# A change to a kernel

A Trainium2 kernel in Tile for eight cores. Each change is traced through the code before it is run; then its result is given, and at the end why.

## The reference

~~~python
import numpy as np
import jax
import jax.numpy as jnp
def _softmax(x, axis=-1):
    return jax.nn.softmax(x, axis=axis)
def _gelu(x):
    return jax.nn.gelu(x, approximate=True)
def _silu(x):
    return jax.nn.silu(x)
def _sigmoid(x):
    return jax.nn.sigmoid(x)
def _layernorm(x, axis=-1, eps=1e-05):
    m = jnp.mean(x, axis=axis, keepdims=True)
    v = jnp.var(x, axis=axis, keepdims=True)
    return (x - m) / jnp.sqrt(v + eps)
def _scatter_add(tgt, idx, src, axis=0):
    return tgt.at[idx].add(src)
def _segment_sum(src, seg, n):
    return jax.ops.segment_sum(src, seg, n)
kernel_name = 'mk_adj_resnorm_d2_adj_r2_7d6f2f'
def setup_float32(seed: int=0):
    np.random.seed(seed)
    _w = jnp.asarray
    def _rec_inputs():
        import jax
        import jax.numpy as jnp
        _gk = jax.random.key(0)
        x = -0.0002928 + 1 * jax.random.normal(jax.random.fold_in(_gk, 1), (2048, 512), jnp.float32)
        _a = jax.random.bernoulli(jax.random.fold_in(_gk, 2), 0.000976562, (2048, 2048))
        _a = jnp.logical_or(_a, jnp.swapaxes(_a, -1, -2))
        _a = jnp.logical_or(_a, jnp.eye(2048, dtype=bool))
        _af = _a.astype(jnp.float32)
        adj = _af
        return (x, adj)
    x, adj = _rec_inputs()
    def _L0_gnn_setup():
        import jax, jax.numpy as jnp
        import numpy as np
        N = 2048
        D_IN = 512
        H = 16
        DH = D_IN // H
        ALPHA = 0.2
        MASK_VAL = -65500.0
        key = jax.random.key(0)
        ks = jax.random.split(key, 7)
        x = jax.random.normal(ks[0], (N, D_IN), dtype=jnp.float32)
        adj = jax.random.randint(ks[1], (N, N), 0, 2).astype(jnp.float32)
        s = 1.0 / np.sqrt(D_IN)
        W_seq = jax.random.normal(ks[2], (D_IN, D_IN), dtype=jnp.float32) * s
        a1 = jax.random.normal(ks[3], (DH,), dtype=jnp.float32) / np.sqrt(DH)
        a2 = jax.random.normal(ks[4], (DH,), dtype=jnp.float32) / np.sqrt(DH)
        W_out = jax.random.normal(ks[5], (D_IN, D_IN), dtype=jnp.float32) * s
        b_out = jax.random.normal(ks[6], (D_IN,), dtype=jnp.float32) * 0.01
        return {'x': x, 'adj': adj, 'W_seq': W_seq, 'a1': a1, 'a2': a2, 'W_out': W_out, 'b_out': b_out}
    _L0_gnn_all = _L0_gnn_setup()
    _L0_gnn_in = {k: v for k, v in _L0_gnn_all.items() if k in ('W_seq', 'a1', 'a2', 'W_out', 'b_out')}
    del _L0_gnn_all
    def _L1_gnn_setup():
        import jax, jax.numpy as jnp
        import numpy as np
        ALPHA = 0.2
        NEG = -9000000000000000.0
        N, NFEAT, NHID, NHEADS = (2048, 512, 64, 8)
        EMB = NHID * NHEADS
        key = jax.random.key(0)
        ks = jax.random.split(key, 16)
        x = jax.random.normal(ks[0], (N, NFEAT), dtype=jnp.float32)
        adj = (jax.random.uniform(ks[1], (N, N)) < 0.01).astype(jnp.float32)
        adj = jnp.maximum(adj, jnp.eye(N, dtype=jnp.float32))
        s = 0.05
        W = jax.random.normal(ks[2], (NHEADS, NFEAT, NHID), dtype=jnp.float32) * s
        a1 = jax.random.normal(ks[3], (NHEADS, NHID), dtype=jnp.float32) * s
        a2 = jax.random.normal(ks[4], (NHEADS, NHID), dtype=jnp.float32) * s
        W1 = jax.random.normal(ks[5], (EMB // 2, EMB), dtype=jnp.float32) * s
        b1 = jnp.zeros((EMB // 2,), dtype=jnp.float32)
        W2 = jax.random.normal(ks[6], (NFEAT // 4, EMB // 2), dtype=jnp.float32) * s
        b2 = jnp.zeros((NFEAT // 4,), dtype=jnp.float32)
        W3 = jax.random.normal(ks[7], (NFEAT // 2, NFEAT // 4), dtype=jnp.float32) * s
        b3 = jnp.zeros((NFEAT // 2,), dtype=jnp.float32)
        W4 = jax.random.normal(ks[8], (NFEAT, NFEAT // 2), dtype=jnp.float32) * s
        b4 = jnp.zeros((NFEAT,), dtype=jnp.float32)
        return {'x': x, 'adj': adj, 'W': W, 'a1': a1, 'a2': a2, 'W1': W1, 'b1': b1, 'W2': W2, 'b2': b2, 'W3': W3, 'b3': b3, 'W4': W4, 'b4': b4}
    _L1_gnn_all = _L1_gnn_setup()
    _L1_gnn_in = {k: v for k, v in _L1_gnn_all.items() if k in ('W', 'a1', 'a2', 'W1', 'b1', 'W2', 'b2', 'W3', 'b3', 'W4', 'b4')}
    del _L1_gnn_all
    return {'x': x, 'adj': adj, 'L0_gnn_W_seq': _L0_gnn_in['W_seq'], 'L0_gnn_a1': _L0_gnn_in['a1'], 'L0_gnn_a2': _L0_gnn_in['a2'], 'L0_gnn_W_out': _L0_gnn_in['W_out'], 'L0_gnn_b_out': _L0_gnn_in['b_out'], 'L1_gnn_W': _L1_gnn_in['W'], 'L1_gnn_a1': _L1_gnn_in['a1'], 'L1_gnn_a2': _L1_gnn_in['a2'], 'L1_gnn_W1': _L1_gnn_in['W1'], 'L1_gnn_b1': _L1_gnn_in['b1'], 'L1_gnn_W2': _L1_gnn_in['W2'], 'L1_gnn_b2': _L1_gnn_in['b2'], 'L1_gnn_W3': _L1_gnn_in['W3'], 'L1_gnn_b3': _L1_gnn_in['b3'], 'L1_gnn_W4': _L1_gnn_in['W4'], 'L1_gnn_b4': _L1_gnn_in['b4']}
def reference_float32(x, adj, L0_gnn_W_seq, L0_gnn_a1, L0_gnn_a2, L0_gnn_W_out, L0_gnn_b_out, L1_gnn_W, L1_gnn_a1, L1_gnn_a2, L1_gnn_W1, L1_gnn_b1, L1_gnn_W2, L1_gnn_b2, L1_gnn_W3, L1_gnn_b3, L1_gnn_W4, L1_gnn_b4):
    import jax
    import jax.numpy as jnp
    def _L0_gnn_ref(x, adj, W_seq, a1, a2, W_out, b_out):
        import jax, jax.numpy as jnp
        import numpy as np
        N = 2048
        D_IN = 512
        H = 16
        DH = D_IN // H
        ALPHA = 0.2
        MASK_VAL = -65500.0
        seq = (x @ W_seq).reshape(N, H, DH)
        score1 = jnp.einsum('nhd,d->hn', seq, a1)
        score2 = jnp.einsum('nhd,d->hn', seq, a2)
        scores = score1[:, :, None] + score2[:, None, :]
        scores = jax.nn.leaky_relu(scores, negative_slope=ALPHA)
        scores = scores + (1.0 - adj)[None, :, :] * MASK_VAL
        attn = jax.nn.softmax(scores, axis=-1)
        hidden = jnp.einsum('hij,jhd->ihd', attn, seq).reshape(N, D_IN)
        hidden = hidden @ W_out + b_out
        return jax.nn.elu(hidden)
    def _L1_gnn_ref(x, adj, W, a1, a2, W1, b1, W2, b2, W3, b3, W4, b4):
        import jax, jax.numpy as jnp
        import numpy as np
        ALPHA = 0.2
        NEG = -9000000000000000.0
        N, NFEAT, NHID, NHEADS = (2048, 512, 64, 8)
        EMB = NHID * NHEADS
        Wh = jnp.einsum('nf,hfd->hnd', x, W)
        e_src = jnp.einsum('hnd,hd->hn', Wh, a1)
        e_dst = jnp.einsum('hnd,hd->hn', Wh, a2)
        e = jax.nn.leaky_relu(e_src[:, :, None] + e_dst[:, None, :], ALPHA)
        e = jnp.where(adj[None] > 0, e, NEG)
        att = jax.nn.softmax(e, axis=-1)
        h = jnp.einsum('hnm,hmd->hnd', att, Wh)
        h = jax.nn.elu(h)
        enc = jnp.transpose(h, (1, 0, 2)).reshape(x.shape[0], -1)
        out = jax.nn.relu(enc @ W1.T + b1)
        out = jax.nn.relu(out @ W2.T + b2)
        out = jax.nn.relu(out @ W3.T + b3)
        out = out @ W4.T + b4
        return out
    x = _layernorm(x + _L0_gnn_ref(x, adj, L0_gnn_W_seq, L0_gnn_a1, L0_gnn_a2, L0_gnn_W_out, L0_gnn_b_out), axis=-1)
    x = _layernorm(x + _L1_gnn_ref(x, adj, L1_gnn_W, L1_gnn_a1, L1_gnn_a2, L1_gnn_W1, L1_gnn_b1, L1_gnn_W2, L1_gnn_b2, L1_gnn_W3, L1_gnn_b3, L1_gnn_W4, L1_gnn_b4), axis=-1)
    return x
_drawn_inputs = setup_float32
def setup_float32(seed=0):
    import zlib
    import numpy as np
    out = dict(_drawn_inputs(seed))
    spreads = {'L1_gnn_b1': (0.0, 0.67),
     'L1_gnn_b2': (0.0, 0.347),
     'L1_gnn_b3': (0.0, 0.1),
     'L1_gnn_b4': (0.0, 0.1)}
    factors = {'L0_gnn_b_out': 6.994, 'L1_gnn_a1': 23.466, 'L1_gnn_a2': 3.733}
    for name, (base, spread) in spreads.items():
        noise = np.random.default_rng([zlib.crc32(name.encode()), seed]).standard_normal(out[name].shape)
        drawn = base * np.exp(spread * noise) if base else spread * noise
        out[name] = jnp.asarray(drawn.astype(out[name].dtype))
    for name, factor in factors.items():
        out[name] = (out[name] * factor).astype(out[name].dtype)
    return out
def setup_inputs():
    return {k: jnp.asarray(v).astype(jnp.bfloat16) for k, v in setup_float32(0).items()}
def reference(**inputs):
    out = reference_float32(**{k: v.astype(jnp.float32) for k, v in inputs.items()})
    return jax.tree.map(lambda v: v.astype(jnp.bfloat16), out)
~~~

## The kernel

This version passes the check below.

~~~python
import contextlib
import concourse.bass as bass
import concourse.tile as tile
from concourse import mybir
from concourse.masks import make_identity
from concourse.kernels.custom_comms.mesh import tile_mesh_alltoall_device
from concourse.kernels.custom_comms.subchip_allgather import get_dma_mask_from_physical
from concourse.libnrt import PhysicalAddress
from concourse.replica_groups import logical_to_physical_core_id
BF = mybir.dt.bfloat16
F32 = mybir.dt.float32
A = mybir.AluOpType
AF = mybir.ActivationFunctionType
COMPUTE = {
    mybir.EngineType.PE, mybir.EngineType.DVE, mybir.EngineType.Activation, mybir.EngineType.Pool,
}
GROUPS = [list(range(8))]
N = 2048
D = 512
NT = N // 128
CLAMP = 40.0
EPS = 1e-5
PLAN0 = (
    "D4 D2 A0 M4 D5 P2 E4 A1 D6 M5 A3 M6 E5 M1 E6 P0 A7 E2 D11 E1 D10 M11 A12 M7 "
    "E11 A8 P3 M12 E0 E7 D9 A14 E12 M8 M9 E8 A17 P10 E3 D16 D20 E9 A13 M16 M17 E16 A15 M13 "
    "P14 E17 E10 M20 E13 A18 D21 E20 D22 A19 M18 P15 E14 M21 E18 A24 M19 E21 M22 A29 E19 D25 P24 E22 "
    "E15 D23 A26 M29 M23 E29 A30 M26 E23 P25 E24 A27 D31 E26 M30 M31 A28 E30 M27 E31 E25 M28 E27 E28 "
)
PLAN1 = (
    "A1 D0 D8 D4 A2 M8 P0 M1 E8 A3 M2 E1 M4 E2 A7 D9 P3 E4 D10 E0 A6 M7 M10 E7 "
    "A12 M6 E10 P9 E3 D5 A13 E6 M12 D11 A14 E12 M13 P5 E9 M11 E13 M14 E11 D15 E14 M15 E5 E15 "
)
def input_shard_spec():
    return {"x": (("core_a", "core_b", "hbm"), None)}
def kernel(tc, ins, outs):
    nc = tc.nc
    out = outs[0]
    with (
        tc.sbuf_pool(name="const", bufs=1) as cp,
        tc.sbuf_pool(name="work", bufs=1) as wp,
        tc.sbuf_pool(name="ring", bufs=4) as rp,
        tc.psum_pool(name="acc", bufs=1) as ap_,
        tc.psum_pool(name="ps", bufs=4) as pp,
    ):
        ident = cp.tile([128, 128], BF, name="ident")
        x_sb = cp.tile([128, 2, D], BF, name="x_sb")
        w0 = cp.tile([128, 4, D], BF, name="w0")
        wo = cp.tile([128, 4, D], BF, name="wo")
        w1g = cp.tile([128, 4, 8, 64], BF, name="w1g")
        m1t = cp.tile([128, 4, 256], BF, name="m1t")
        m2t = cp.tile([128, 2, 128], BF, name="m2t")
        m3t = cp.tile([128, 1, 256], BF, name="m3t")
        m4t = cp.tile([128, 2, 512], BF, name="m4t")
        adjT = cp.tile([128, NT, N], BF, name="adjT")
        av1 = cp.tile([128, 2, 4], BF, name="av1")
        bo = cp.tile([1, D], BF, name="bo")
        b4 = cp.tile([1, D], BF, name="b4")
        b123 = cp.tile([128, 5], BF, name="b123")
        bias = cp.tile([128, 5], F32, name="bias")
        ones = cp.tile([1, 128], BF, name="ones")
        col1 = cp.tile([128, 1], BF, name="col1")
        wz = cp.tile([128, 512], BF, name="wz")
        nc.vector.memset(wz[:], 0.0)
        make_identity(nc, ident[:])
        nc.vector.memset(ones[:], 1.0)
        nc.vector.memset(col1[:], 1.0)
        def warm(n, after=None):
            src = wz[:] if after is None else after
            t = pp.tile([128, 512], F32, name="warm", tag="warm", bufs=1)
            for _ in range(n):
                nc.tensor.matmul(t[:], lhsT=wz[:, 0:128], rhs=src, start=True, stop=True, skip_group_check=True)
        warm(8)
        nc.scalar.preload_act_table_set("natural_log_exp_and_others")
        nc.scalar.dma_start(w0[:], ins["L0_gnn_W_seq"][:, :].rearrange("(k p) f -> p k f", p=128))
        def adj_load(j0, j1):
            nc.sync.dma_start_transpose(adjT[:, j0:j1, :], ins["adj"][:, j0 * 128 : j1 * 128])
        def late_loads():
            for kt in range(4):
                nc.sync.dma_start(
                    w1g[:, kt], ins["L1_gnn_W"][:, kt * 128 : kt * 128 + 128, :].rearrange("h p d -> p h d")
                )
            nc.sync.dma_start(wo[:], ins["L0_gnn_W_out"][:, :].rearrange("(k p) f -> p k f", p=128))
            with nc.allow_non_contiguous_dma(reason="small vectors"):
                for i, nm in enumerate(("L1_gnn_a1", "L1_gnn_a2")):
                    nc.sync.dma_start(av1[:, i], ins[nm][:, :].flatten().rearrange("(q p) -> p q", p=128))
                nc.sync.dma_start(b123[:, 0:2], ins["L1_gnn_b1"][:].rearrange("(m p) -> p m", p=128))
                nc.sync.dma_start(b123[:, 2:3], ins["L1_gnn_b2"][:].unsqueeze(1))
                nc.sync.dma_start(b123[:, 3:5], ins["L1_gnn_b3"][:].rearrange("(m p) -> p m", p=128))
            nc.sync.dma_start(bo[:], ins["L0_gnn_b_out"][:].unsqueeze(0))
            nc.sync.dma_start(b4[:], ins["L1_gnn_b4"][:].unsqueeze(0))
        ab0 = cp.tile([128, 4, 32], BF, name="ab0")
        ab1 = cp.tile([128, 4, 16], BF, name="ab1")
        sel = cp.tile([128, 2, 128], BF, name="sel")
        epsc = cp.tile([128, 1], F32, name="epsc")
        nc.vector.memset(sel[:], 0.0)
        for i in range(2):
            for g in range(4):
                o = (g // 2) * 4 + 2 * i + g % 2
                nc.vector.memset(sel[32 * g : 32 * g + 32, i, o : o + 121 : 40], 1.0)
        nc.vector.memset(ab1[:], 0.0)
        nc.vector.memset(epsc[:], EPS)
        f1 = ab1[:].rearrange("p a b -> p (a b)")
        def early_vectors(arow):
            arep = cp.tile([1, 2, 4, 32], BF, name="arep")
            nc.vector.tensor_copy(arep[:], arow[:].unsqueeze(2).to_broadcast([1, 2, 4, 32]))
            ac = pp.tile([128, 2], F32, name="ac", tag="ps")
            for i in range(2):
                nc.tensor.matmul(
                    ac[:, i : i + 1], lhsT=arep[:, i].rearrange("p a b -> p (a b)"), rhs=ones[:, 0:1],
                    start=True, stop=True,
                )
            acs = cp.tile([128, 2], F32, name="acs")
            nc.vector.tensor_copy(acs[:], ac[:])
            t0 = cp.tile([128, 128], BF, name="abt")
            nc.vector.tensor_scalar(t0[:], sel[:, 0, :], acs[:, 0:1], None, A.mult)
            nc.vector.scalar_tensor_tensor(
                ab0[:].rearrange("p a b -> p (a b)"), sel[:, 1, :], acs[:, 1:2], t0[:], A.mult, A.add
            )
        def late_vectors():
            nc.vector.tensor_copy(bias[:], b123[:])
            for i in range(2):
                for g in range(2):
                    o = 2 * g + i
                    nc.vector.tensor_copy(f1[64 * g : 64 * g + 64, o : o + 61 : 20], av1[64 * g : 64 * g + 64, i, :])
        def transpose_weight(w, name):
            wT = wp.tile([128, 4, D], BF, name=name + "T", tag="wT")
            for q in range(4):
                t = pp.tile([128, 4, 128], BF, name="tp", tag="ps")
                for kt in range(4):
                    nc.tensor.transpose(t[:, kt, :], w[:, kt, q * 128 : q * 128 + 128], ident[:])
                cpy = nc.vector.tensor_copy if q % 2 == 0 else nc.scalar.copy
                cpy(wT[:, q, :], t[:].rearrange("p a b -> p (a b)"))
            return wT
        def fold(wT, ab, ncol, name):
            ps = pp.tile([128, 4, ncol], F32, name="fold", tag="ps")
            for kt in range(4):
                for q in range(4):
                    nc.tensor.matmul(
                        ps[:, kt, :], lhsT=wT[:, q, kt * 128 : kt * 128 + 128], rhs=ab[:, q, :],
                        start=(q == 0), stop=(q == 3),
                    )
            wa = cp.tile([128, 4, ncol], BF, name=name + "A")
            nc.vector.tensor_copy(wa[:], ps[:])
            return wa
        def transpose_rows(src, name, evac=None):
            dst = wp.tile([128, 4, 2, 128], BF, name=name, tag="tr", bufs=2)
            for rb in range(2):
                t = pp.tile([128, 4, 128], BF, name="tp", tag="ps")
                for k in range(4):
                    nc.tensor.transpose(t[:, k, :], src(rb, k), ident[:])
                if evac is not None:
                    evac(dst[:, :, rb, :], t[:])
                elif rb == 0:
                    nc.vector.tensor_copy(dst[:, :, rb, :], t[:])
                else:
                    nc.scalar.copy(dst[:, :, rb, :], t[:])
            return dst
        def project(xT, w, get_wa, nh, name):
            width = 32 + 2 * nh
            snd = wp.tile([128, 8, 2, width], F32, name=name + "snd", tag="snd")
            rcv = cp.tile([128, 8, 2, width], F32, name=name + "rcv")
            sb = snd[:].rearrange("p s b w -> p (s b w)").bitcast(BF).rearrange("p (s b w) -> p s b w", s=8, b=2)
            wa = None
            for rb in range(2):
                ps = pp.tile([128, D], F32, name="proj", tag="ps")
                for k in range(4):
                    nc.tensor.matmul(ps[:], lhsT=xT[:, k, rb, :], rhs=w[:, k, :], start=(k == 0), stop=(k == 3))
                v = ps[:].rearrange("p (s c) -> p s c", s=8)
                if rb == 0:
                    nc.vector.tensor_copy(sb[:, :, rb, 0:64], v)
                    wa = get_wa()
                else:
                    nc.scalar.copy(sb[:, :, rb, 0:64], v)
            ss = pp.tile([128, 2, 8, 2 * nh], F32, name="score", tag="ps")
            for rb in range(2):
                for k in range(4):
                    nc.tensor.matmul(ss[:, rb], lhsT=xT[:, k, rb, :], rhs=wa[:, k, :], start=(k == 0), stop=(k == 3))
            nc.vector.tensor_copy(snd[:, :, :, 32:].rearrange("p s b w -> p b s w"), ss[:])
            tile_mesh_alltoall_device(
                tc,
                rcv[:].rearrange("p r b w -> p r (b w)"),
                snd[:].rearrange("p r b w -> p r (b w)"),
                replica_groups=GROUPS,
            )
            return rcv, sb
        def out_of_range(s2, nh, name):
            mx = wp.tile([128, 2], F32, name=name + "mx")
            bad = wp.tile([128, 1], BF, name=name + "bad")
            cnt = wp.tile([1, 1], mybir.dt.int32, name=name + "cnt")
            s2v = s2.rearrange("p j h -> p h j")
            nc.vector.tensor_reduce(mx[:, 0:1], s2v, mybir.AxisListType.XY, A.max)
            nc.vector.tensor_reduce(mx[:, 1:2], s2v, mybir.AxisListType.XY, A.min)
            nc.vector.tensor_scalar(mx[:, 1:2], mx[:, 1:2], -1.0, mx[:, 0:1], A.mult, A.max)
            nc.vector.tensor_scalar(bad[:], mx[:, 0:1], mx[:, 1:2], CLAMP, A.max, A.is_gt)
            t = pp.tile([1, 1], F32, name="cnt", tag="ps")
            nc.tensor.matmul(t[:], lhsT=bad[:], rhs=col1[:], start=True, stop=True)
            nc.vector.tensor_copy(cnt[:], t[:])
            return nc.values_load(cnt[:], min_val=0, max_val=128)
        def attend_true_max(rcv, nh, dh, layer, hid, name):
            r32 = rcv[:].rearrange("p r b w -> p (r b) w")
            rbf = rcv[:].rearrange("p r b w -> p (r b w)").bitcast(BF).rearrange("p (j w) -> p j w", j=NT)
            s1 = r32[:, :, 32 : 32 + nh]
            s2 = r32[:, :, 32 + nh : 32 + 2 * nh]
            big = 65500.0 if layer == 0 else 9e15
            at = (lambda h: bass.ds(h, 1)) if nh > 1 else (lambda h: slice(0, 1))
            parts = [wp.tile([128, NT], BF, name=name + "sp%d" % i) for i in range(3)]
            rest = wp.tile([128, NT], F32, name=name + "rest")
            s1h = wp.tile([128, NT], F32, name=name + "s1h")
            seq = wp.tile([128, NT, dh], BF, name=name + "seq")
            with tc.For_i(0, nh, 1) if nh > 1 else contextlib.nullcontext(0) as h:
                nc.vector.tensor_copy(rest[:].unsqueeze(2), s2[:, :, at(h)])
                nc.vector.tensor_copy(s1h[:].unsqueeze(2), s1[:, :, at(h)])
                nc.vector.tensor_copy(
                    seq[:], rbf[:, :, bass.ds(h * dh, dh)] if nh > 1 else rbf[:, :, 0:dh]
                )
                for i in range(3):
                    nc.vector.tensor_copy(parts[i][:], rest[:])
                    if i < 2:
                        nc.vector.tensor_tensor(rest[:], rest[:], parts[i][:], A.subtract)
                S2 = [rp.tile([128, 1024], F32, name="S2" + name, tag="ep", bufs=3) for _ in range(2)]
                for c in range(4):
                    ub = pp.tile([128, 512], F32, name="ub", tag="ps")
                    for j in range(4):
                        for i in range(3):
                            nc.tensor.matmul(
                                ub[:, j * 128 : j * 128 + 128],
                                lhsT=parts[i][:, 4 * c + j : 4 * c + j + 1].to_broadcast([128, 128]),
                                rhs=ident[:], start=(i == 0), stop=(i == 2),
                            )
                    nc.vector.tensor_copy(S2[c // 2][:, c % 2 * 512 : c % 2 * 512 + 512], ub[:])
                with tc.For_i(0, NT, 1) as it:
                    an = rp.tile([128, N], BF, name="t" + name, tag="e", bufs=8)
                    nc.sync.dma_start(an[:], ins["adj"][bass.ds(it * 128, 128), :])
                    m = wp.tile([128, 7], F32, name="fm", tag="fm")
                    nc.vector.tensor_copy(m[:, 6:7], s1h[:, bass.ds(it, 1)])
                    es = []
                    for c in range(2):
                        e = rp.tile([128, 1024], F32, name="t" + name, tag="e", bufs=8)
                        f = rp.tile([128, 1024], F32, name="t" + name, tag="e", bufs=8)
                        ac = an[:, c * 1024 : c * 1024 + 1024]
                        nc.vector.tensor_scalar(f[:], S2[c][:], m[:, 6:7], None, A.add)
                        nc.vector.scalar_tensor_tensor(e[:], f[:], 0.2, f[:], A.mult, A.max)
                        if layer:
                            nc.vector.tensor_scalar(f[:], ac, 0.0, None, A.is_gt)
                            nc.vector.tensor_scalar(f[:], f[:], big, -big, A.mult, A.add)
                        else:
                            nc.vector.tensor_scalar(f[:], ac, big, -big, A.mult, A.add)
                        nc.vector.tensor_tensor(e[:], e[:], f[:], A.add)
                        nc.vector.tensor_reduce(m[:, c : c + 1], e[:], mybir.AxisListType.X, A.max)
                        es.append(e)
                    nc.vector.tensor_scalar(m[:, 0:1], m[:, 0:1], m[:, 1:2], -1.0, A.max, A.mult)
                    p = rp.tile([128, N], BF, name="e" + name, tag="e", bufs=8)
                    for c in range(2):
                        nc.scalar.activation(
                            p[:, c * 1024 : c * 1024 + 1024], es[c][:], AF.Exp, bias=m[:, 0:1], accum_out=m[:, 2 + c : 3 + c]
                        )
                    nc.vector.tensor_tensor(m[:, 4:5], m[:, 2:3], m[:, 3:4], A.add)
                    nc.vector.reciprocal(m[:, 5:6], m[:, 4:5])
                    pT = rp.tile([128, NT, 128], BF, name="e" + name, tag="ep", bufs=3)
                    for q in range(4):
                        t = pp.tile([128, 4, 128], BF, name="tp", tag="ps")
                        for k in range(4):
                            jt = 4 * q + k
                            nc.tensor.transpose(t[:, k, :], p[:, jt * 128 : jt * 128 + 128], ident[:])
                        nc.vector.tensor_copy(pT[:, 4 * q : 4 * q + 4, :], t[:])
                    o = pp.tile([128, dh], F32, name="fo", tag="ps")
                    for jt in range(NT):
                        nc.tensor.matmul(
                            o[:], lhsT=pT[:, jt, :], rhs=seq[:, jt, :], start=(jt == 0), stop=(jt == NT - 1)
                        )
                    nc.vector.tensor_scalar(hid[:, bass.ds(it, 1), at(h), :], o[:].unsqueeze(1).unsqueeze(1), m[:, 5:6], None, A.mult)
        def attend(rcv, nh, dh, plan, hid, name, nwarm, late=None):
            r32 = rcv[:].rearrange("p r b w -> p (r b) w")
            rbf = rcv[:].rearrange("p r b w -> p (r b w)").bitcast(BF).rearrange("p (j w) -> p j w", j=NT)
            s1 = r32[:, :, 32 : 32 + nh]
            s2 = r32[:, :, 32 + nh : 32 + 2 * nh]
            s1c = wp.tile([128, NT, nh], F32, name=name + "s1c")
            ucol = wp.tile([128, NT, nh], BF, name=name + "ucol")
            wcol = wp.tile([128, NT, nh], F32, name=name + "wcol")
            nwcol = wp.tile([128, NT, nh], F32, name=name + "nwcol")
            es2 = wp.tile([128, NT, nh], F32, name=name + "es2")
            el2 = wp.tile([128, NT, nh], F32, name=name + "el2")
            V = wp.tile([128, NT, nh, dh + 1], BF, name=name + "V", tag="V")
            L = wp.tile([128, NT, nh, dh + 1], BF, name=name + "L", tag="L")
            U = [wp.tile([128, N], BF, name=name + "U%d" % h, tag="U%d" % h) for h in range(nh)]
            nc.vector.tensor_scalar(s1c[:], s1, CLAMP, -CLAMP, A.min, A.max)
            nc.scalar.activation(ucol[:], s1c[:], AF.Exp, scale=0.8)
            nc.scalar.activation(wcol[:], s2, AF.Exp, scale=-0.8)
            nc.vector.tensor_scalar(nwcol[:], wcol[:], -1.0, None, A.mult)
            nc.scalar.activation(es2[:], s2, AF.Exp)
            nc.scalar.activation(el2[:], s2, AF.Exp, scale=0.2)
            for h in range(nh):
                for c in range(2):
                    ub = pp.tile([128, 1024], BF, name="ub", tag="ps")
                    for j in range(8):
                        nc.tensor.transpose(
                            ub[:, j * 128 : j * 128 + 128],
                            ucol[:, 8 * c + j, h : h + 1].to_broadcast([128, 128]), ident[:],
                        )
                    if c == 0:
                        nc.vector.tensor_copy(U[h][:, c * 1024 : c * 1024 + 1024], ub[:])
                    else:
                        nc.scalar.copy(U[h][:, c * 1024 : c * 1024 + 1024], ub[:])
            for dst, f in ((V, es2), (L, el2)):
                nc.gpsimd.tensor_tensor(
                    dst[:, :, :, 0:dh], rbf[:, :, 0:64].rearrange("p j (h d) -> p j h d", h=nh),
                    f[:].unsqueeze(3).to_broadcast([128, NT, nh, dh]), A.mult,
                )
                nc.gpsimd.tensor_copy(dst[:, :, :, dh : dh + 1], f[:].unsqueeze(3))
            far = out_of_range(s2, nh, name)
            acc = ap_.tile([128, 3, 512], F32, name="acc", tag="acc")
            cell = nh * (dh + 1)
            started = set()
            def accumulate(lhs, rhs, h, last):
                for ib in range(NT):
                    b, c = divmod(ib, 7)
                    o = c * cell + h * (dh + 1)
                    nc.tensor.matmul(
                        acc[:, b, o : o + dh + 1], lhsT=lhs[:, ib * 128 : ib * 128 + 128], rhs=rhs,
                        start=b not in started, stop=last, skip_group_check=True,
                    )
                    started.add(b)
            tokens = plan.split()
            units = {}
            with tc.manual_schedule(engines=COMPUTE):
                for pos, token in enumerate(tokens):
                    if pos == len(tokens) * 6 // 7:
                        if late is not None:
                            late()
                    op, k = token[0], int(token[1:])
                    jt, h = divmod(k, nh)
                    if op in "AD":
                        tag, bufs = ("ep", 3) if "P%d" % k in tokens else ("e", 8)
                        e = units[k] = rp.tile([128, N], BF, name=tag + name, tag=tag, bufs=bufs)
                        if op == "A":
                            nc.scalar.activation(e[:], U[h][:], AF.Relu, bias=nwcol[:, jt, h : h + 1])
                        else:
                            nc.vector.tensor_scalar(e[:], U[h][:], wcol[:, jt, h : h + 1], None, A.max)
                    elif op in "MP":
                        eng = nc.gpsimd if op == "P" else nc.vector
                        eng.tensor_tensor(units[k][:], units[k][:], adjT[:, jt, :], A.mult)
                    else:
                        if "A%d" % k in tokens:
                            accumulate(adjT[:, jt, :], L[:, jt, h, :], h, False)
                        accumulate(units[k], V[:, jt, h, :], h, pos == len(tokens) - 1)
            warm(nwarm, units[int(tokens[-1][1:])][:, 0:512])
            for b in range(3):
                n = min(7, NT - 7 * b)
                v = acc[:, b, 0 : n * cell].rearrange("p (i h d) -> p i h d", i=n, h=nh)
                rec = wp.tile([128, 7, nh, 1], F32, name=name + "rec%d" % b)
                nc.vector.reciprocal(rec[:, :n], v[:, :, :, dh : dh + 1])
                nc.vector.tensor_tensor(
                    hid[:, 7 * b : 7 * b + n], v[:, :, :, 0:dh], rec[:, :n].to_broadcast([128, n, nh, dh]), A.mult
                )
            with tc.If(far > 0, preferred_fallthrough_block=False):
                attend_true_max(rcv, nh, dh, 0 if nh == 2 else 1, hid, name)
        def to_rows(hid, name, evac=None):
            hr = cp.tile([128, 2, 8, 64], BF, name=name + "hr")
            tile_mesh_alltoall_device(
                tc, hr[:], hid[:].rearrange("p (s b) h d -> p s b (h d)", b=2), "R P S b c -> S P b R c",
                replica_groups=GROUPS,
            )
            return transpose_rows(
                lambda rb, k: hr[:, rb, 2 * k : 2 * k + 2, :].rearrange("p a b -> p (a b)"), name + "hT", evac
            )
        def layernorm(r, dst):
            st = wp.tile([128, 6], F32, name="bnst", tag="bnst", bufs=2)
            mv = wp.tile([128, 2], F32, name="bnmv", tag="bnmv", bufs=2)
            ln = wp.tile([128, 1], F32, name="bnln", tag="bnln", bufs=2)
            rs = wp.tile([128, 1], F32, name="bnrs", tag="bnrs", bufs=2)
            nc.vector.bn_stats(st[:], r)
            nc.vector.bn_aggr(mv[:], st[:])
            nc.scalar.activation(ln[:], mv[:, 1:2], AF.Ln, bias=epsc[:])
            nc.scalar.activation(rs[:], ln[:], AF.Exp, scale=-0.5)
            nc.vector.tensor_scalar(dst, r, mv[:, 0:1], rs[:], A.subtract, A.mult)
            return mv, rs
        with tc.manual_schedule(engines={mybir.EngineType.SP}):
            nc.sync.dma_start(x_sb[:], ins["x"][:, :].rearrange("(b p) f -> p b f", p=128))
            arow = cp.tile([1, 2, 32], BF, name="arow")
            for i, nm in enumerate(("L0_gnn_a1", "L0_gnn_a2")):
                nc.sync.dma_start(arow[:, i, :], ins[nm][:].unsqueeze(0))
            early_vectors(arow)
            xT = transpose_rows(lambda rb, k: x_sb[:, rb, k * 128 : k * 128 + 128], "xT")
            adj_load(0, 1)
            adj_load(1, 2)
            w0T = transpose_weight(w0[:], "w0")
            rcv0, snd0 = project(xT, w0[:], lambda: fold(w0T, ab0, 32, "w0"), 2, "l0")
            stage = adjT[:, NT - 2 : NT, :].rearrange("p j (i c) -> p (j i c)", c=256).rearrange("p (i c) -> p i c", c=256)
            nc.sync.dma_start(stage, ins["adj"][:, 256:512].rearrange("(i p) c -> p i c", p=128))
            for jt in range(2):
                for c in range(2):
                    t = pp.tile([128, 1024], BF, name="tp", tag="ps")
                    for i in range(8):
                        nc.tensor.transpose(
                            t[:, i * 128 : i * 128 + 128], stage[:, 8 * c + i, jt * 128 : jt * 128 + 128], ident[:]
                        )
                    if c == 0:
                        nc.vector.tensor_copy(adjT[:, 2 + jt, c * 1024 : c * 1024 + 1024], t[:])
                    else:
                        nc.scalar.copy(adjT[:, 2 + jt, c * 1024 : c * 1024 + 1024], t[:])
            for j in range(4, NT, 2):
                adj_load(j, j + 2)
            late_loads()
            nc.sync.dma_start_transpose(m1t[:], ins["L1_gnn_W1"][:, :])
            nc.sync.dma_start_transpose(m2t[:], ins["L1_gnn_W2"][:, :])
            nc.sync.dma_start_transpose(m3t[:], ins["L1_gnn_W3"][:, :])
            nc.sync.dma_start_transpose(m4t[:], ins["L1_gnn_W4"][:, :])
        warm(4, snd0[:, :, 0, 0:64])
        w1v = w1g[:].rearrange("p k h d -> p k (h d)")
        wa1 = []
        def late():
            late_vectors()
            wa1.append(fold(transpose_weight(w1v, "w1"), ab1, 16, "w1"))
        hb0 = wp.tile([128, NT, 2, 32], BF, name="hb0")
        attend(rcv0, 2, 32, PLAN0, hb0, "l0", 14, late)
        hT = to_rows(hb0, "l0")
        x1 = wp.tile([128, 2, D], F32, name="x1")
        x1b = wp.tile([128, 2, D], BF, name="x1b")
        for rb in range(2):
            y = pp.tile([128, D], F32, name="y", tag="ps")
            nc.tensor.matmul(y[:], lhsT=ones[:], rhs=bo[:], start=True, stop=False)
            for k in range(4):
                nc.tensor.matmul(y[:], lhsT=hT[:, k, rb, :], rhs=wo[:, k, :], start=False, stop=(k == 3))
            ex = wp.tile([128, D], F32, name="ex", tag="ex", bufs=2)
            z = wp.tile([128, D], F32, name="z", tag="z", bufs=2)
            nc.scalar.activation(ex[:], y[:], AF.Exp)
            nc.vector.scalar_tensor_tensor(z[:], ex[:], 1.0, x_sb[:, rb, :], A.min, A.add)
            nc.vector.scalar_tensor_tensor(z[:], y[:], 0.0, z[:], A.max, A.add)
            mv, rs = layernorm(z[:], x1b[:, rb, :])
            nc.gpsimd.tensor_scalar(x1[:, rb, :], z[:], mv[:, 0:1], rs[:], A.subtract, A.mult)
        x1T = transpose_rows(lambda rb, k: x1b[:, rb, k * 128 : k * 128 + 128], "x1T")
        rcv1, snd1 = project(x1T, w1v, lambda: wa1[0], 1, "l1")
        warm(10, snd1[:, :, 0, 0:64])
        hid1 = wp.tile([128, NT, 1, 64], BF, name="hid1")
        attend(rcv1, 1, 64, PLAN1, hid1, "l1", 18)
        def elu_evac(dst, src):
            e = wp.tile([128, 512], F32, name="eh", tag="eh", bufs=2)
            e = e[:].rearrange("p (a b) -> p a b", a=4)
            nc.scalar.activation(e, src, AF.Exp)
            nc.vector.tensor_scalar(e, e, -1.0, 0.0, A.add, A.min)
            nc.vector.tensor_tensor(dst, src, e, A.max)
        eT = to_rows(hid1, "l1", elu_evac)
        eTv = eT[:].rearrange("p k b r -> p k (b r)")
        def dense(nk, nm, wT, src, bcol, name):
            dst = wp.tile([128, nm, 256], BF, name=name)
            ps = pp.tile([128, nm, 256], F32, name=name + "p", tag="ps")
            for m in range(nm):
                for k in range(nk):
                    nc.tensor.matmul(
                        ps[:, m, :], lhsT=wT[:, k, m * 128 : m * 128 + 128], rhs=src[:, k, :],
                        start=(k == 0), stop=(k == nk - 1),
                    )
            for m in range(nm):
                nc.vector.tensor_scalar(dst[:, m, :], ps[:, m, :], bias[:, bcol + m : bcol + m + 1], 0.0, A.add, A.max)
            return dst
        o1 = dense(4, 2, m1t, eTv, 0, "o1")
        o2 = dense(2, 1, m2t, o1[:], 2, "o2")
        o3 = dense(1, 2, m3t, o2[:], 3, "o3")
        yo = wp.tile([128, 2, D], BF, name="yo")
        for rb in range(2):
            y = pp.tile([128, D], F32, name="y2", tag="ps")
            nc.tensor.matmul(y[:], lhsT=ones[:], rhs=b4[:], start=True, stop=False)
            for k in range(2):
                nc.tensor.matmul(y[:], lhsT=o3[:, k, rb * 128 : rb * 128 + 128], rhs=m4t[:, k, :], start=False, stop=(k == 1))
            z = wp.tile([128, D], F32, name="z2", tag="z", bufs=2)
            nc.vector.tensor_tensor(z[:], y[:], x1[:, rb, :], A.add)
            layernorm(z[:], yo[:, rb, :])
        H = D // 2
        every = adjT[:, 0:4, :].rearrange("p j (r c f) -> p (j r c) f", r=2, c=4).rearrange("p (c r) f -> p c r f", c=4)
        yv = yo[:].rearrange("p b (c f) -> p (b c) f", c=2)
        with tc.collective(replica_groups=GROUPS, sems=4, shared_outs=[every]) as cc:
            for arm in tc.SwitchCoreId([mybir.EngineType.Pool], n=256):
                rank = arm.logical % 8
                phys = [
                    logical_to_physical_core_id(arm.logical - rank + r, arm.node_id_4 & 1, trn_type="TRN2")
                    for r in range(8)
                ]
                root = PhysicalAddress.from_phys(phys[0])
                masks = [get_dma_mask_from_physical(p, phys[0]) for p in phys]
                for c in range(4):
                    cc.remote_dma(
                        every[:, c, rank], yv[:, c, :], remote_sem=cc.sems[c], pid=root.pnc, routing_id=root.rid,
                        dma_engine_mask=masks[rank],
                    )
                if rank == 0:
                    for c in range(4):
                        cc.wait_inc(cc.sems[c], sum(m.bit_count() for m in masks), acquire=[every[:, c]])
        ov = out[:, :].rearrange("(r b p) (c f) -> b c p r f", b=2, p=128, c=2)
        for c in range(4):
            nc.sync.dma_start(ov[c // 2, c % 2], every[:, c])
~~~

## The check

Each version is built for the chip and then run in the instruction-level simulator with its race detector on. The run must end, and the outputs must be finite and agree with the reference within bounds. A version can fail by a data race, a semaphore race, a deadlock, NaN or inf, wrong values, a read of memory that it has not written, or a refusal by the build. The simulator fills memory that was never written with NaN and refuses most reads of bytes that still belong to an earlier tile. Tile gives a tile its slot at its first write; tiles of one tag take their slots in the order in which the code first writes them, while other ready work may be reordered; a deadlock over slots is found when the kernel is built.

## Change 1, to the kernel above

~~~diff
--- before.py
+++ after.py
@@ -69,9 +69,11 @@
             t = pp.tile([128, 512], F32, name="warm", tag="warm", bufs=1)
             for _ in range(n):
                 nc.tensor.matmul(t[:], lhsT=wz[:, 0:128], rhs=src, start=True, stop=True, skip_group_check=True)
-        warm(8)
+        warm(12)
+        arow = cp.tile([1, 2, 32], BF, name="arow")
+        for i, nm in enumerate(("L0_gnn_a1", "L0_gnn_a2")):
+            nc.scalar.dma_start(arow[:, i, :], ins[nm][:].unsqueeze(0))
         nc.scalar.preload_act_table_set("natural_log_exp_and_others")
-        nc.scalar.dma_start(w0[:], ins["L0_gnn_W_seq"][:, :].rearrange("(k p) f -> p k f", p=128))
         def adj_load(j0, j1):
             nc.sync.dma_start_transpose(adjT[:, j0:j1, :], ins["adj"][:, j0 * 128 : j1 * 128])
         def late_loads():
@@ -131,7 +133,7 @@
                 cpy = nc.vector.tensor_copy if q % 2 == 0 else nc.scalar.copy
                 cpy(wT[:, q, :], t[:].rearrange("p a b -> p (a b)"))
             return wT
-        def fold(wT, ab, ncol, name):
+        def fold_sums(wT, ab, ncol):
             ps = pp.tile([128, 4, ncol], F32, name="fold", tag="ps")
             for kt in range(4):
                 for q in range(4):
@@ -139,9 +141,13 @@
                         ps[:, kt, :], lhsT=wT[:, q, kt * 128 : kt * 128 + 128], rhs=ab[:, q, :],
                         start=(q == 0), stop=(q == 3),
                     )
+            return ps
+        def fold_copy(ps, ncol, name):
             wa = cp.tile([128, 4, ncol], BF, name=name + "A")
             nc.vector.tensor_copy(wa[:], ps[:])
             return wa
+        def fold(wT, ab, ncol, name):
+            return fold_copy(fold_sums(wT, ab, ncol), ncol, name)
         def transpose_rows(src, name, evac=None):
             dst = wp.tile([128, 4, 2, 128], BF, name=name, tag="tr", bufs=2)
             for rb in range(2):
@@ -269,12 +275,12 @@
                             o[:], lhsT=pT[:, jt, :], rhs=seq[:, jt, :], start=(jt == 0), stop=(jt == NT - 1)
                         )
                     nc.vector.tensor_scalar(hid[:, bass.ds(it, 1), at(h), :], o[:].unsqueeze(1).unsqueeze(1), m[:, 5:6], None, A.mult)
-        def attend(rcv, nh, dh, plan, hid, name, nwarm, late=None):
+        def attend(rcv, nh, dh, plan, hid, name, nwarm, early=None, late=None):
             r32 = rcv[:].rearrange("p r b w -> p (r b) w")
             rbf = rcv[:].rearrange("p r b w -> p (r b w)").bitcast(BF).rearrange("p (j w) -> p j w", j=NT)
             s1 = r32[:, :, 32 : 32 + nh]
             s2 = r32[:, :, 32 + nh : 32 + 2 * nh]
-            s1c = wp.tile([128, NT, nh], F32, name=name + "s1c")
+            s12c = wp.tile([128, NT, 2 * nh], F32, name=name + "s12c")
             ucol = wp.tile([128, NT, nh], BF, name=name + "ucol")
             wcol = wp.tile([128, NT, nh], F32, name=name + "wcol")
             nwcol = wp.tile([128, NT, nh], F32, name=name + "nwcol")
@@ -283,24 +289,25 @@
             V = wp.tile([128, NT, nh, dh + 1], BF, name=name + "V", tag="V")
             L = wp.tile([128, NT, nh, dh + 1], BF, name=name + "L", tag="L")
             U = [wp.tile([128, N], BF, name=name + "U%d" % h, tag="U%d" % h) for h in range(nh)]
-            nc.vector.tensor_scalar(s1c[:], s1, CLAMP, -CLAMP, A.min, A.max)
-            nc.scalar.activation(ucol[:], s1c[:], AF.Exp, scale=0.8)
-            nc.scalar.activation(wcol[:], s2, AF.Exp, scale=-0.8)
+            s12 = r32[:, :, 32 : 32 + 2 * nh]
+            nc.vector.tensor_scalar(s12c[:], s12, CLAMP, -CLAMP, A.min, A.max)
+            s1c, s2c = s12c[:, :, 0:nh], s12c[:, :, nh : 2 * nh]
+            nc.scalar.activation(ucol[:], s1c, AF.Exp, scale=0.8)
+            nc.scalar.activation(wcol[:], s2c, AF.Exp, scale=-0.8)
             nc.vector.tensor_scalar(nwcol[:], wcol[:], -1.0, None, A.mult)
-            nc.scalar.activation(es2[:], s2, AF.Exp)
-            nc.scalar.activation(el2[:], s2, AF.Exp, scale=0.2)
+            nc.scalar.activation(es2[:], s2c, AF.Exp)
+            nc.scalar.activation(el2[:], s2c, AF.Exp, scale=0.2)
             for h in range(nh):
-                for c in range(2):
-                    ub = pp.tile([128, 1024], BF, name="ub", tag="ps")
-                    for j in range(8):
+                for j0, j1, cpy in ((0, 8, nc.vector.tensor_copy), (8, 12, nc.scalar.copy), (12, 16, nc.vector.tensor_copy)):
+                    ub = pp.tile([128, (j1 - j0) * 128], BF, name="ub", tag="ps")
+                    for j in range(j0, j1):
                         nc.tensor.transpose(
-                            ub[:, j * 128 : j * 128 + 128],
-                            ucol[:, 8 * c + j, h : h + 1].to_broadcast([128, 128]), ident[:],
+                            ub[:, (j - j0) * 128 : (j - j0) * 128 + 128],
+                            ucol[:, j, h : h + 1].to_broadcast([128, 128]), ident[:],
                         )
-                    if c == 0:
-                        nc.vector.tensor_copy(U[h][:, c * 1024 : c * 1024 + 1024], ub[:])
-                    else:
-                        nc.scalar.copy(U[h][:, c * 1024 : c * 1024 + 1024], ub[:])
+                    cpy(U[h][:, j0 * 128 : j1 * 128], ub[:])
+            if early is not None:
+                early()
             for dst, f in ((V, es2), (L, el2)):
                 nc.gpsimd.tensor_tensor(
                     dst[:, :, :, 0:dh], rbf[:, :, 0:64].rearrange("p j (h d) -> p j h d", h=nh),
@@ -324,9 +331,8 @@
             units = {}
             with tc.manual_schedule(engines=COMPUTE):
                 for pos, token in enumerate(tokens):
-                    if pos == len(tokens) * 6 // 7:
-                        if late is not None:
-                            late()
+                    if late is not None and pos in late:
+                        late[pos]()
                     op, k = token[0], int(token[1:])
                     jt, h = divmod(k, nh)
                     if op in "AD":
@@ -363,30 +369,39 @@
             return transpose_rows(
                 lambda rb, k: hr[:, rb, 2 * k : 2 * k + 2, :].rearrange("p a b -> p (a b)"), name + "hT", evac
             )
-        def layernorm(r, dst):
+        def moments(r):
             st = wp.tile([128, 6], F32, name="bnst", tag="bnst", bufs=2)
             mv = wp.tile([128, 2], F32, name="bnmv", tag="bnmv", bufs=2)
+            nc.vector.bn_stats(st[:], r)
+            nc.vector.bn_aggr(mv[:], st[:])
+            return mv
+        def inv_std(mv):
             ln = wp.tile([128, 1], F32, name="bnln", tag="bnln", bufs=2)
             rs = wp.tile([128, 1], F32, name="bnrs", tag="bnrs", bufs=2)
-            nc.vector.bn_stats(st[:], r)
-            nc.vector.bn_aggr(mv[:], st[:])
             nc.scalar.activation(ln[:], mv[:, 1:2], AF.Ln, bias=epsc[:])
             nc.scalar.activation(rs[:], ln[:], AF.Exp, scale=-0.5)
+            return rs
+        def layernorm(r, dst):
+            mv = moments(r)
+            rs = inv_std(mv)
             nc.vector.tensor_scalar(dst, r, mv[:, 0:1], rs[:], A.subtract, A.mult)
-            return mv, rs
         with tc.manual_schedule(engines={mybir.EngineType.SP}):
+            nc.sync.dma_start(w0[:], ins["L0_gnn_W_seq"][:, :].rearrange("(k p) f -> p k f", p=128))
             nc.sync.dma_start(x_sb[:], ins["x"][:, :].rearrange("(b p) f -> p b f", p=128))
-            arow = cp.tile([1, 2, 32], BF, name="arow")
-            for i, nm in enumerate(("L0_gnn_a1", "L0_gnn_a2")):
-                nc.sync.dma_start(arow[:, i, :], ins[nm][:].unsqueeze(0))
-            early_vectors(arow)
-            xT = transpose_rows(lambda rb, k: x_sb[:, rb, k * 128 : k * 128 + 128], "xT")
             adj_load(0, 1)
             adj_load(1, 2)
             w0T = transpose_weight(w0[:], "w0")
+            xT = transpose_rows(lambda rb, k: x_sb[:, rb, k * 128 : k * 128 + 128], "xT")
+            early_vectors(arow)
             rcv0, snd0 = project(xT, w0[:], lambda: fold(w0T, ab0, 32, "w0"), 2, "l0")
             stage = adjT[:, NT - 2 : NT, :].rearrange("p j (i c) -> p (j i c)", c=256).rearrange("p (i c) -> p i c", c=256)
             nc.sync.dma_start(stage, ins["adj"][:, 256:512].rearrange("(i p) c -> p i c", p=128))
+            for j in range(4, NT - 2, 2):
+                adj_load(j, j + 2)
+        warm(4, snd0[:, :, 0, 0:64])
+        w1v = w1g[:].rearrange("p k h d -> p k (h d)")
+        wa1 = []
+        def finish_stage():
             for jt in range(2):
                 for c in range(2):
                     t = pp.tile([128, 1024], BF, name="tp", tag="ps")
@@ -398,38 +413,72 @@
                         nc.vector.tensor_copy(adjT[:, 2 + jt, c * 1024 : c * 1024 + 1024], t[:])
                     else:
                         nc.scalar.copy(adjT[:, 2 + jt, c * 1024 : c * 1024 + 1024], t[:])
-            for j in range(4, NT, 2):
-                adj_load(j, j + 2)
-            late_loads()
-            nc.sync.dma_start_transpose(m1t[:], ins["L1_gnn_W1"][:, :])
-            nc.sync.dma_start_transpose(m2t[:], ins["L1_gnn_W2"][:, :])
-            nc.sync.dma_start_transpose(m3t[:], ins["L1_gnn_W3"][:, :])
-            nc.sync.dma_start_transpose(m4t[:], ins["L1_gnn_W4"][:, :])
-        warm(4, snd0[:, :, 0, 0:64])
-        w1v = w1g[:].rearrange("p k h d -> p k (h d)")
-        wa1 = []
-        def late():
-            late_vectors()
-            wa1.append(fold(transpose_weight(w1v, "w1"), ab1, 16, "w1"))
+            with tc.manual_schedule(engines={mybir.EngineType.SP}):
+                adj_load(NT - 2, NT)
+                late_loads()
+                nc.sync.dma_start_transpose(m1t[:], ins["L1_gnn_W1"][:, :])
+                nc.sync.dma_start_transpose(m2t[:], ins["L1_gnn_W2"][:, :])
+                nc.sync.dma_start_transpose(m3t[:], ins["L1_gnn_W3"][:, :])
+                nc.sync.dma_start_transpose(m4t[:], ins["L1_gnn_W4"][:, :])
+        w1T = wp.tile([128, 4, D], BF, name="w1T", tag="wT")
+        late_ps = {}
+        def late_transpose(q):
+            t = late_ps[q] = pp.tile([128, 4, 128], BF, name="tp", tag="ps")
+            for kt in range(4):
+                nc.tensor.transpose(t[:, kt, :], w1v[:, kt, q * 128 : q * 128 + 128], ident[:])
+        def late_copy(q):
+            cpy = nc.vector.tensor_copy if q % 2 == 0 else nc.scalar.copy
+            cpy(w1T[:, q, :], late_ps[q][:].rearrange("p a b -> p (a b)"))
+        def late_fold():
+            late_ps["f"] = fold_sums(w1T, ab1, 16)
+        def late_fold_copy():
+            wa1.append(fold_copy(late_ps["f"], 16, "w1"))
+        late = {77: late_vectors, 87: late_fold, 91: late_fold_copy}
+        for q in range(4):
+            late[70 + 2 * q] = lambda q=q: late_transpose(q)
+            late[78 + 2 * q] = lambda q=q: late_copy(q)
         hb0 = wp.tile([128, NT, 2, 32], BF, name="hb0")
-        attend(rcv0, 2, 32, PLAN0, hb0, "l0", 14, late)
-        hT = to_rows(hb0, "l0")
+        attend(rcv0, 2, 32, PLAN0, hb0, "l0", 14, finish_stage, late)
         x1 = wp.tile([128, 2, D], F32, name="x1")
         x1b = wp.tile([128, 2, D], BF, name="x1b")
-        for rb in range(2):
-            y = pp.tile([128, D], F32, name="y", tag="ps")
-            nc.tensor.matmul(y[:], lhsT=ones[:], rhs=bo[:], start=True, stop=False)
-            for k in range(4):
-                nc.tensor.matmul(y[:], lhsT=hT[:, k, rb, :], rhs=wo[:, k, :], start=False, stop=(k == 3))
-            ex = wp.tile([128, D], F32, name="ex", tag="ex", bufs=2)
-            z = wp.tile([128, D], F32, name="z", tag="z", bufs=2)
-            nc.scalar.activation(ex[:], y[:], AF.Exp)
-            nc.vector.scalar_tensor_tensor(z[:], ex[:], 1.0, x_sb[:, rb, :], A.min, A.add)
-            nc.vector.scalar_tensor_tensor(z[:], y[:], 0.0, z[:], A.max, A.add)
-            mv, rs = layernorm(z[:], x1b[:, rb, :])
-            nc.gpsimd.tensor_scalar(x1[:, rb, :], z[:], mv[:, 0:1], rs[:], A.subtract, A.mult)
-        x1T = transpose_rows(lambda rb, k: x1b[:, rb, k * 128 : k * 128 + 128], "x1T")
-        rcv1, snd1 = project(x1T, w1v, lambda: wa1[0], 1, "l1")
+        with tc.manual_schedule(engines={mybir.EngineType.PE, mybir.EngineType.DVE, mybir.EngineType.Activation}):
+            hT = to_rows(hb0, "l0")
+            ys = []
+            for rb in range(2):
+                y = pp.tile([128, D], F32, name="y", tag="ps")
+                nc.tensor.matmul(y[:], lhsT=ones[:], rhs=bo[:], start=True, stop=False)
+                for k in range(4):
+                    nc.tensor.matmul(y[:], lhsT=hT[:, k, rb, :], rhs=wo[:, k, :], start=False, stop=(k == 3))
+                ys.append(y)
+            warm(14, hT[:, :, 1, :])
+            exs = [wp.tile([128, D], F32, name="ex%d" % rb) for rb in range(2)]
+            zs = [wp.tile([128, D], F32, name="z%d" % rb) for rb in range(2)]
+            for rb in range(2):
+                nc.scalar.activation(exs[rb][:], ys[rb][:], AF.Exp)
+            def residual(rb):
+                nc.vector.scalar_tensor_tensor(zs[rb][:], exs[rb][:], 1.0, x_sb[:, rb, :], A.min, A.add)
+                nc.vector.scalar_tensor_tensor(zs[rb][:], ys[rb][:], 0.0, zs[rb][:], A.max, A.add)
+            residual(0)
+            m0 = moments(zs[0][:])
+            residual(1)
+            r0 = inv_std(m0)
+            shift = wp.tile([128, 1], F32, name="shift")
+            nc.vector.tensor_scalar(shift[:], m0[:, 0:1], r0[:], -1.0, A.mult, A.mult)
+            nc.scalar.activation(x1b[:, 0, :], zs[0][:], AF.Identity, bias=shift[:], scale=r0[:])
+            m1 = moments(zs[1][:])
+            r1 = inv_std(m1)
+            x1T = wp.tile([128, 4, 2, 128], BF, name="x1T", tag="tr", bufs=2)
+            def turn(rb):
+                t = pp.tile([128, 4, 128], BF, name="tp", tag="ps")
+                for k in range(4):
+                    nc.tensor.transpose(t[:, k, :], x1b[:, rb, k * 128 : k * 128 + 128], ident[:])
+                nc.vector.tensor_copy(x1T[:, :, rb, :], t[:])
+            nc.vector.tensor_scalar(x1b[:, 1, :], zs[1][:], m1[:, 0:1], r1[:], A.subtract, A.mult)
+            turn(0)
+            turn(1)
+            rcv1, snd1 = project(x1T, w1v, lambda: wa1[0], 1, "l1")
+        for rb, (m, r) in enumerate(((m0, r0), (m1, r1))):
+            nc.gpsimd.tensor_scalar(x1[:, rb, :], zs[rb][:], m[:, 0:1], r[:], A.subtract, A.mult)
         warm(10, snd1[:, :, 0, 0:64])
         hid1 = wp.tile([128, NT, 1, 64], BF, name="hid1")
         attend(rcv1, 1, 64, PLAN1, hid1, "l1", 18)
@@ -462,7 +511,7 @@
             nc.tensor.matmul(y[:], lhsT=ones[:], rhs=b4[:], start=True, stop=False)
             for k in range(2):
                 nc.tensor.matmul(y[:], lhsT=o3[:, k, rb * 128 : rb * 128 + 128], rhs=m4t[:, k, :], start=False, stop=(k == 1))
-            z = wp.tile([128, D], F32, name="z2", tag="z", bufs=2)
+            z = zs[rb]
             nc.vector.tensor_tensor(z[:], y[:], x1[:, rb, :], A.add)
             layernorm(z[:], yo[:, rb, :])
         H = D // 2
~~~

### Trace

1. The diff, hunk by hunk.
- `warm(8)` becomes `warm(12)`; `arow` is created early and filled by `nc.scalar.dma_start`; the `w0` load leaves the scalar queue.
- `fold` splits into `fold_sums` (PSUM tag `ps`) and `fold_copy`.
- `attend` gains `early`. `s1c` becomes one tile `s12c` [128,16,2nh], so s2 is clamped too. The U build runs in three pieces 0-8, 8-12, 12-16, and then `early()` runs.
- `late` becomes a dict keyed by position.
- `layernorm` splits into `moments` and `inv_std`.
- The SP block is reordered: `w0`, `x_sb`, adj 0, adj 1, then project, `stage`, adj 4..13. `finish_stage` takes the stage transposes, adj 14-15, the late loads and m1t..m4t.
- `w1T` (tag `wT`) and `late_ps` (tag `ps`) are handled at positions 70..91.
- The layer-0 tail goes into a PE/DVE/Activation manual block with `ex0/ex1`, `z0/z1`, `shift` and `x1T` (tag `tr`). The `x1` writes come after it.
- The final `z` reuses `zs[rb]`.

2. Who writes `arow` and `ab0` before use? Both `nc.scalar.dma_start(arow[:, i, :], ...)` precede `early_vectors(arow)`, which writes `ab0` after the `sel` memsets. The only reader is `fold(w0T, ab0, 32, "w0")`, run inside `project`, one line after `early_vectors(arow)`. `w0[:]` is now loaded first in the SP block, ahead of `transpose_weight`. These close.

3. `fold` keeps its arithmetic: `fold_copy(fold_sums(wT, ab, ncol), ncol, name)`. The PSUM tile is 4*32*4 = 512 bytes, one bank. Each group runs start to stop before the next opens, so clearing a bank's bits does not cut an open sum.

4. The clamp. With nh=2, `s12` is columns 32..35 and `s12c[:, :, 0:2]` / `[:, :, 2:4]` are s1 / s2. With nh=1 it is 32..33. Could clamping s2 alter results? `out_of_range(s2, nh, name)` still takes the raw `s2`. Any |s2| > 40 gives `bad`, then `far > 0`, and `attend_true_max` rewrites all of `hid` from the raw scores in `rcv`. With no such value the clamp is the identity. The values stand.

5. The U pieces. The first tile is [128,1024] BF = 2048 bytes and the others are 1024 bytes. At j=8 the offset is 0, at j=11 it is 384; at j=12 it is 0, at j=15 it is 384. The copies cover 0:1024, 1024:1536 and 1536:2048, all of U. The transposes write unit-stride even runs, which the Trainium skill's PSUM page says land in place. One engine evacuates each tile, so no bank is shared by two readers.

6. `stage` and adjT rows 14, 15. `stage` aliases `adjT[:, 14:16]`. `range(4, NT - 2, 2)` loads 4,6,8,10,12, covering rows 4..13. `finish_stage` transposes stage into rows 2 and 3 and only then traces `adj_load(NT - 2, NT)`. Tile orders that write after the PE reads. Is any row used unwritten? `early()` runs ahead of the token loop, so `M4` (jt=2) and later `M30` (jt=15) both find a traced writer. The SP manual block is not nested in the COMPUTE one, since `early()` has returned by then.

7. `late` positions. PLAN0 holds 32 units with a producer, a mask and an E each: 96 tokens. The largest key is 91, so every entry fires. Keys 70,72,74,76 transpose; 77 is vectors; 78,80,82,84 copy; 87 folds; 91 copies. No key collides. `lambda q=q` binds q. `w1g`, `av1` and `b123` are loaded in `finish_stage`, traced earlier. `late_fold` at 87 follows both the `ab1` writes (77) and all `w1T` copies (84). `wa1[0]` exists before layer 1's project.

8. Can the four held PSUM tiles deadlock? Tag `ps` has 4 slots. After position 76 all four hold transposes. Between 70 and 78 the loop writes only `acc`, another tag. Earlier users (`ub`, the four stage tiles, `cnt`) each have their copy traced beforehand. The fold at 87 is the fifth and takes the slot freed by the copy at 78. On the engines: PE at 87 waits for a DVE copy at 78, which waits for PE at 70. The chain points backward in position, so it ends. PSUM holds 3 + 1 + 4 = 8 banks, as before.

9. `w1T` shares `wT`, bufs=1, with `w0T`. It is created early but first written at 78; `w0T` is last read by the layer-0 fold, long before. No cycle.

10. The tail block. PSUM order: two `tp` in `to_rows`, y0, y1, turn 0, turn 1, proj 0, proj 1, score. The first four fill the slots. turn 0 and 1 need the `tp` copies, already traced. proj 0 and 1 need y0 and y1 read by exp and `residual`, both traced before. score needs turn 0's copy. In DVE order, `x1b[:, 1]` is written before the turn 0 copy, and that does not wait on anything PE holds behind turn 0. `turn(0)` reads `x1b[:, 0]`, written by ScalarE. No cycle appears. `warm(14, hT[:, :, 1, :])` has a 4x128 = 512 column rhs and its own bank.

11. Is the ScalarE normalisation right? shift = mean * rstd * -1, and Identity gives rstd*z + shift = (z-mean)*rstd. The skill's ScalarE page allows [128,1] pointers for scale and bias, and identity is a cheap filler function present in every set. The same-engine pair ln then rs is ordered by Tile's semaphores.

12. Rotations. `bnmv` and `bnrs` have bufs=2, with m0,m1 and r0,r1 live until the GpSimd `x1` writes. The third tiles arrive in the final layernorm, after those writes in code. `tr`: xT, l0hT, x1T, l1hT; x1T takes xT's slot, finished in project. l1hT waits for hT, whose last read is the warm-up.

13. `zs[rb]` at the end overwrites z0/z1 in `nc.vector.tensor_tensor(z[:], y[:], x1[:, rb, :], A.add)`. GpSimd read zs to make x1; the new write reads x1 and so comes after. Do `z0` and `z1` have separate bytes with bufs=1? `parts` in `attend_true_max` uses the same form, `name + "sp%d" % i` with no tag, and its three tiles are all read together in one loop, which would be impossible in one slot. So the name decides the tag.

14. Space: `ex` and `z` were two buffers each and are now two tiles each, equal. `s12c` adds 128 + 64 bytes and `shift` 32. The growth is small.

15. Collectives inside manual order. `to_rows` and layer 1's `project` now call `tile_mesh_alltoall_device` under a PE/DVE/Activation order. The helper's body is not printed, so its engines are unknown. Layer 0's call already sat in an SP manual block, which does not settle this case. In code order every send has its source written before it (`snd` by `nc.vector.tensor_copy(snd[...], ss[:])`), so an order kept as written is executable. The m1t..m4t crossbar transposes are traced before the second all-to-all, and Tile serialises transposes against remote sends.

16. Weighing. No fault follows from the printed lines. The riskiest new accesses are the four `late_ps` tiles filling every `ps` slot, closed by the copy at 78 preceding the fold at 87, and the stage overwrite, closed by `adj_load(NT - 2, NT)` being traced after its transposes. What remains is the unseen collective helper under manual order. The forecast is a pass.

Verdict before the run: it passes the check (chance of passing: 84 in 100).

### Result

The version passed the check.

## Why change 1 passed

A near version produced NaN or inf:

~~~text
concourse.bass_interp.WorkerFailure: Worker process crashed during simulation: 1 (exit code 1), 2 (exit code 1), 3 (exit code 1), 4 (exit code 1), 5 (exit code 1), 6 (exit code 1), 7 (exit code 1), 8 (exit code 1)
Worker 1 raised bass_rust.NonfiniteError: l0rec0_1392 has 384 nonfinite elements, 0.6696428571428571%
(The other workers' errors are in this exception's `raised`, and on stderr.)
~~~

From that version to this one (the hunks that bear on the fault; 2 others are left out):

~~~diff
--- before.py
+++ after.py
@@ -395,11 +397,6 @@
             stage = adjT[:, NT - 2 : NT, :].rearrange("p j (i c) -> p (j i c)", c=256).rearrange("p (i c) -> p i c", c=256)
             nc.sync.dma_start(stage, ins["adj"][:, 256:512].rearrange("(i p) c -> p i c", p=128))
-            for j in range(4, NT, 2):
+            for j in range(4, NT - 2, 2):
                 adj_load(j, j + 2)
-            late_loads()
-            nc.sync.dma_start_transpose(m1t[:], ins["L1_gnn_W1"][:, :])
-            nc.sync.dma_start_transpose(m2t[:], ins["L1_gnn_W2"][:, :])
-            nc.sync.dma_start_transpose(m3t[:], ins["L1_gnn_W3"][:, :])
-            nc.sync.dma_start_transpose(m4t[:], ins["L1_gnn_W4"][:, :])
         warm(4, snd0[:, :, 0, 0:64])
         w1v = w1g[:].rearrange("p k h d -> p k (h d)")
@@ -417,4 +414,11 @@
                     else:
                         nc.scalar.copy(adjT[:, 2 + jt, c * 1024 : c * 1024 + 1024], t[:])
+            with tc.manual_schedule(engines={mybir.EngineType.SP}):
+                adj_load(NT - 2, NT)
+                late_loads()
+                nc.sync.dma_start_transpose(m1t[:], ins["L1_gnn_W1"][:, :])
+                nc.sync.dma_start_transpose(m2t[:], ins["L1_gnn_W2"][:, :])
+                nc.sync.dma_start_transpose(m3t[:], ins["L1_gnn_W3"][:, :])
+                nc.sync.dma_start_transpose(m4t[:], ins["L1_gnn_W4"][:, :])
         w1T = wp.tile([128, 4, D], BF, name="w1T", tag="wT")
         late_ps = {}
~~~

The easiest place to break is `stage`, which is a view of `adjT[:, NT - 2 : NT, :]`. It holds adjacency columns 256 to 511 until PE transposes them into `adjT` rows 2 and 3. Rows 14 and 15 then need the same bytes for their own data. In this version the early loop is `range(4, NT - 2, 2)`, and `adj_load(NT - 2, NT)` is traced in `finish_stage` after the transposes, so Tile makes the load wait for their reads.

The near version looped over `range(4, NT, 2)` before `early()` ran. The load of rows 14 and 15 was therefore traced between the write of `stage` and its reads. Tile kept that order, so there was no race, but the transposes read the wrong matrix.

Rows 2 and 3 then lacked the self edges of nodes 256 to 511. A node with no other surviving edge gets denominator 0, and `nc.vector.reciprocal` gives inf. The message fits: 384 of 57344 (128·7·2·32, the broadcast read of `l0rec0`) is 12 reciprocals of 32 copies each, consistent with six nodes in two heads. The clamp of s2 also differs but is unlikely to matter, since layer 0's scores are far too small for exp to overflow. Neither edit was run alone. The deciding rule, dependencies follow trace order, comes from the code and Tile's tracking.

On a chip. No chip run of this version is shown, and a pass in the simulator leaves that open.

The trace in hindsight. The forecast was right. Step 6 decided it: it names the alias of `stage` with rows 14 and 15 and closes on `adj_load(NT - 2, NT)` being traced after the transposes, which is the line the near version lacks. Recounted: 96 tokens in PLAN0, largest late key 91, the `late_ps` slot freed at 78 before the fold at 87, and 512 bytes for the layer-0 fold tile.

Step 15 rested on the unprinted body of `tile_mesh_alltoall_device`; the pass settles for the checker that its placement under the PE/DVE/Activation order builds and ends. Step 13 inferred separate slots for `z0` and `z1` from the form of `parts`; the pass fits that.

To carry over. When a staging buffer borrows the bytes of a later load and its readers are moved later in the code, check that the load that reclaims those bytes moved behind them too, because Tile keeps the traced order and reports no race.
